# A change to a kernel

A Trainium2 kernel in raw Bass. Each change is traced through the code before it is run; then its result is given, and at the end why.

## The inputs

From the reference program:

~~~python
kernel_name = 'mk_gnn_preln_d2_gnn_r8_c13c04'
~~~

The reference program's inputs, by name, type and shape:

~~~text
x: float32 [6250, 160]
src: int32 [106250]
dst: int32 [106250]
edge_attr_16: float32 [106250, 16]
edge_attr_4: float32 [106250, 4]
edge_attr_8: float32 [106250, 8]
L0_gnn_W1_s: float32 [64, 64]
L0_gnn_W1_v: float32 [32, 32]
L0_gnn_fc_w1: float32 [8, 64]
L0_gnn_fc_b1: float32 [64]
L0_gnn_fc_w2: float32 [64, 192]
L0_gnn_fc_b2: float32 [192]
L0_gnn_W2_s: float32 [96, 96]
L0_gnn_W2_v: float32 [96, 32]
L0_gnn_Wsc_s: float32 [64, 96]
L0_gnn_Wsc_v: float32 [32, 32]
L1_gnn_gamma_s: float32 [64]
L1_gnn_beta_s: float32 [64]
L1_gnn_gamma_v: float32 [32]
L1_gnn_Ws_src: float32 [64, 64]
L1_gnn_Wv_src: float32 [32, 32]
L1_gnn_Ws_dst: float32 [64, 64]
L1_gnn_Wv_dst: float32 [32, 32]
L1_gnn_W_rbf: float32 [16, 224]
L1_gnn_W_alpha: float32 [96, 64]
L1_gnn_alpha_dot: float32 [1, 4, 16]
L1_gnn_Ws_val: float32 [96, 64]
L1_gnn_Wv_val: float32 [128, 32]
L1_gnn_Wg: float32 [64, 32]
L1_gnn_w2_ss: float32 [64]
L1_gnn_w2_sv: float32 [64]
L1_gnn_w2_vs: float32 [32]
L1_gnn_w2_vv0: float32 [32]
L1_gnn_w2_vv1: float32 [32]
L1_gnn_Ws_vlin: float32 [96, 64]
L1_gnn_Wv_vlin: float32 [128, 32]
L1_gnn_Wps: float32 [64, 64]
L1_gnn_Wpv: float32 [32, 32]
~~~

## The kernel

This version passes the check below. Parts that the changes do not touch are left out, as marked.

~~~python
from contextlib import ExitStack
import numpy as np
import concourse.bass as bass
from concourse import mybir
F32 = mybir.dt.float32
I32 = mybir.dt.int32
ALU = mybir.AluOpType
ACT = mybir.ActivationFunctionType
AX = mybir.AxisListType.X
P = 128
N = 6250
E = 106250
S0, V0 = 64, 32
D = S0 + 3 * V0
NB0, HID, WN0 = 8, 64, 2 * S0 + 2 * V0
NB1, WN1 = 16, 2 * S0 + 3 * V0
HEADS, AS, AV = 4, 16, 8
LANES = 4
GE = P * LANES
GROUPS = -(-E // GE)
# ... lines 21 to 27 left out
QW = 352
# ... lines 29 to 33 left out
def sweep(eng, n, step, lag=0, first=None, last=0, unroll=2):
    first = first or unroll
    end = n - last - (n - last) % unroll
    for g in range(first):
        step(g - g % unroll, g % unroll)
    with eng.Fori(first, end - unroll + 1, unroll) as i:
        for par in range(unroll):
            step(i, par)
    for g in range(end, n + lag):
        step(g - g % unroll, g % unroll)
def back(i, par, lag, unroll=2):
    q = (par - lag) % unroll
    return i + (par - lag - q), q
def live(i, par, n):
    return not isinstance(i, int) or 0 <= i + par < n
def landed(i, par, slots, n):
    return i * (16 * n // slots) + (par // slots + 1) * 16 * n
def left(i, par, slots, n):
    return i * (16 * n // slots) + par // slots * 16 * n
def uses(i, n):
    return i * (8 * n) + 16 * n
def wait(eng, sem, val):
    if not isinstance(val, int) or val > 0:
        eng.wait_ge(sem, val)
def bc(ap, shape):
    return ap.to_broadcast(shape)
class Kernel:
    def __init__(self, nc, ctx, a):
        self.nc, self.ctx, self.a = nc, ctx, a
        self.psum = ctx.enter_context(nc.psum_tensor("psum", [P, 8 * 512], F32))
# ... lines 64 to 66 left out
        self.table_src = dram("table_src", [NP, D])
        self.table_dst = dram("table_dst", [NP, D])
# ... lines 69 to 74 left out
        sb = self.sb
        self.ident = sb("ident", [P, P])
# ... lines 77 to 82 left out
    def bank(self, i, n=1):
        return self.psum[:, 512 * i:512 * (i + n)]
    def wait(self, eng, sem, val):
        wait(eng, sem, val)
        if not isinstance(val, int):
            eng.sem_inc(self.s_begin[eng.engine], 1)
    def sb(self, name, shape, dt=F32, ctx=None):
        return (ctx or self.ctx).enter_context(self.nc.sbuf_tensor(name, shape, dt))
    def sem(self, name):
        return self.ctx.enter_context(self.nc.semaphore(name))
class Chain:
    def __init__(self, eng, sem):
        self.eng, self.sem, self.n = eng, sem, 0
# ... lines 96 to 102 left out
        sb = lambda name, shape, dt=F32: k.sb(name, shape, dt, ctx)
# ... lines 104 to 164 left out
    n, done, r = w.shape[0], 0, 0
# ... lines 166 to 173 left out
def node_phase(k, layer):
    nc, a, W = k.nc, k.a, WINDOWS
    L = f"n{layer}_"
    cols = 352 if layer == 0 else 320
    with ExitStack() as ctx:
        sb = lambda name, shape, dt=F32: k.sb(L + name, shape, dt, ctx)
# ... lines 180 to 189 left out
        s_load, s_zero, s_chain = k.sem(L + "load"), k.sem(L + "zero"), k.sem(L + "chain")
# ... lines 191 to 193 left out
        s_store = [k.sem(L + f"store{q}") for q in range(2)]
        turn_ps = [k.bank(0), k.bank(1)]
# ... lines 196 to 198 left out
        with nc.Block() as block:
# ... lines 200 to 233 left out
            def _(pool):
                pool.memset(wt[:, :, :], 0.0).then_inc(s_zero, 1)
                pool.wait_ge(s_ready, 1)
                def copy(i, par):
                    k.wait(pool, s_turn, i + (par - 1))
                    pool.tensor_copy(stage[:, par, :], feat[:, i + par, :] if isinstance(i, int) else
                                     feat[:, bass.ds(i + par, 1), :]).then_inc(s_stage, 1)
                sweep(pool, W, copy)
            @block.tensor
            def _(pe):
                def turn(i, par):
                    pe.wait_ge(s_stage, i + (par + 1))
                    wait(pe, s_turned, (i + (par - 1)) * 2)
                    pe.transpose(turn_ps[par][:, 0:P], stage[:, par, 0:P], k.ident[:, :])
                    pe.transpose(turn_ps[par][0:D - P, P:2 * P], stage[:, par, P:D], k.ident[:, :]).then_inc(s_turn, 1)
# ... lines 249 to 254 left out
                def step(i, par):
                    if live(i, par, W):
                        turn(i, par)
                    j, q = back(i, par, 1)
                    if live(j, q, W):
                        product(j, q)
# ... lines 261 to 263 left out
            def _(act):
# ... lines 265 to 267 left out
                def evacuate(i, par):
                    act.wait_ge(s_turn, i + (par + 1))
                    wait(act, s_prod, i + (par - 1))
                    act.copy(turned[:, par, 0:P], turn_ps[par][:, 0:P]).then_inc(s_turned, 1)
                    act.copy(turned[0:D - P, par, P:2 * P], turn_ps[par][0:D - P, P:2 * P]).then_inc(s_turned, 1)
                sweep(act, W, evacuate)
            @block.vector
            def _(dve):
# ... lines 276 to 287 left out
                def scale_of(x, scratch, lo, hi, inv_n, turn):
                    link(dve.tensor_tensor(scratch[:, :, lo:hi], x[:, :, lo:hi], x[:, :, lo:hi], ALU.mult))
                    link(dve.tensor_reduce(rstd, scratch[:, :, lo:hi], AX, ALU.add))
                    dve.tensor_scalar(stat[:, 2, :], rstd, inv_n, EPS, ALU.mult, ALU.add).then_inc(s_std_in, 1)
                    dve.wait_ge(s_std_out, turn)
                    link(dve.reciprocal(rstd, stat[:, 3, :]))
                if layer == 0:
                    dve.wait_ge(s_load, 16)
# ... lines 296 to 300 left out
                else:
# ... lines 302 to 305 left out
                    dve.wait_ge(s_load, 48)
# ... lines 307 to 327 left out
                def emit(i, par):
                    dve.wait_ge(s_prod, i + (par + 1))
                    wait(dve, s_store[par], i * (8 * n_store))
# ... lines 331 to 337 left out
def layer0_update(k):
    nc, a, W = k.nc, k.a, WINDOWS
    with ExitStack() as ctx:
        sb = lambda name, shape, dt=F32: k.sb("u_" + name, shape, dt, ctx)
# ... lines 342 to 349 left out
        turn_ps = [k.bank(0), k.bank(1)]
# ... lines 351 to 357 left out
        with nc.Block() as block:
# ... lines 359 to 371 left out
            def _(pe):
                def turn(i, par):
                    pe.wait_ge(s_sums[par], uses(i, 1))
                    wait(pe, s_turned, i + (par - 1))
                    for c in range(4):
                        m = min(P, AGG0 - c * P)
                        ins = pe.transpose(turn_ps[par][0:m, c * P:(c + 1) * P], sums[:, par, c * P:c * P + m], k.ident[:, :])
                    ins.then_inc(s_turn, 1)
                def product(i, par):
                    pe.wait_ge(s_turned, i + (par + 1))
                    wait(pe, s_out, i + (par - 1))
                    for c in range(4):
                        m = min(P, AGG0 - c * P)
                        ins = pe.matmul(prod_ps[par][:, 0:192], turned[0:m, par, c * P:(c + 1) * P], wt[0:m, c, :],
                                        start=(c == 0), stop=(c == 3))
                    ins.then_inc(s_prod, 1)
                def step(i, par):
                    if live(i, par, W):
                        turn(i, par)
                    j, q = back(i, par, 1)
                    if live(j, q, W):
                        product(j, q)
# ... lines 394 to 396 left out
            def _(act):
                def evacuate(i, par):
                    act.wait_ge(s_turn, i + (par + 1))
                    wait(act, s_prod, i + (par - 1))
                    act.copy(turned[:, par, 0:384], turn_ps[par][:, 0:384])
                    act.copy(turned[0:AGG0 - 384, par, 384:512], turn_ps[par][0:AGG0 - 384, 384:512]).then_inc(s_turned, 1)
# ... lines 403 to 406 left out
            def _(dve):
# ... lines 408 to 417 left out
                def add(i, par):
                    dve.wait_ge(s_prod, i + (par + 1))
                    j = bass.ds(i + par, 1)
                    dve.tensor_tensor(k.selfc[:, j, :], k.selfc[:, j, :],
                                      prod_ps[par][:, 0:192].rearrange("p (a n) -> p a n", a=1), ALU.add).then_inc(s_out, 1)
# ... lines 423 to 430 left out
def edges0(k):
    nc, a = k.nc, k.a
    U = 4
    with ExitStack() as ctx:
        sb = lambda name, shape, dt=F32: k.sb("e0_" + name, shape, dt, ctx)
        fc1, b1 = sb("fc1", [NB0, HID]), sb("b1", [HID, 1])
        fc2 = sb("fc2", [HID + 1, WN0])
        idx, dst = sb("idx", [P, U, LANES], I32), sb("dst", [P, U, LANES], I32)
# ... lines 439 to 446 left out
        msg = sb("msg", [P, 2, LANES, AGG0])
        acc = sb("acc", [P, 2, AGG0])
        names = ["weights", "ones", "hid", "hidS", "wps", "vec", "agg", "acc", "x0", "far"]
        s_weights, s_ones, s_hid, s_hidS, s_wps, s_vec, s_agg, s_acc, s_x0, s_far = [k.sem("e0_" + n) for n in names]
        s_load = [k.sem(f"e0_load{q}") for q in range(U)]
# ... lines 452 to 454 left out
        w_ps = [k.bank(q, 2).rearrange("p (l n) -> p l n", l=LANES) for q in (1, 3)]
# ... lines 456 to 458 left out
        with nc.Block() as block:
            @block.sync
            def _(sp):
# ... lines 462 to 465 left out
                def load(i, par):
                    g = sp.value_load(k.step_group[0:1, bass.ds(i + par, 1)], min_val=0, max_val=GROUPS - 1)
                    k.wait(sp, s_gather[par], left(i, par, U, 4))
                    k.wait(sp, s_vec, (i + (par - U + 1)) * NV)
                    k.wait(sp, s_far, (i + (par - U + 1)) * NF)
                    k.wait(sp, s_hid, i + (par - U + 1))
                    for t, name in ((idx, "src_g"), (dst, "dst_g"), (sh, "ea6_g")):
                        out = t[:, par, :, :].rearrange("p l c -> p (l c)") if name == "ea6_g" else t[:, par, :]
                        sp.dma_start(out, a[name][bass.ds(g * P, P), :]).then_inc(s_load[par], 16)
                    sp.dma_start(embed[:, par, :], a["ea8_g"][bass.ds(g * NB0, NB0), :]).then_inc(s_load[par], 16)
# ... lines 476 to 479 left out
                def step(i, par):
                    if live(i, par, STEPS):
                        load(i, par)
                    j, q = back(i, par, 5, U)
                    if live(j, q, STEPS):
                        flush(j, q)
# ... lines 486 to 489 left out
            def _(pool):
                pool.memset(hid[HID:HID + 1, :, :], 1.0).then_inc(s_ones, 1)
                def gather(i, par):
                    k.wait(pool, s_load[par], landed(i, par, U, 4))
                    k.wait(pool, s_vec, (i + (par - U + 1)) * NV)
# ... lines 495 to 502 left out
            def _(pe):
                def hidden(i, par):
                    pe.wait_ge(s_load[par], landed(i, par, U, 4))
                    wait(pe, s_hidS, i + par)
                    pe.matmul(hid_ps[0:HID, :], fc1[:, :], embed[:, par, :], start=True, stop=True).then_inc(s_hid, 1)
                def weights(i, par):
                    pe.wait_ge(s_hidS, i + (par + 1))
                    wait(pe, s_vec, (i + (par - 1)) * NV)
                    for lane in range(LANES):
                        ins = pe.matmul(w_ps[par % 2][:, lane, 0:WN0], hid[:, par % 2, lane * P:(lane + 1) * P], fc2[:, :],
                                        start=True, stop=True)
                    ins.then_inc(s_wps, 1)
                def sums(i, par):
                    pe.wait_ge(s_vec, (i + (par + 1)) * NV)
                    pe.wait_ge(s_far, (i + (par + 1)) * NF)
                    wait(pe, s_acc, i + (par - 1))
                    for lane in range(LANES):
                        ins = pe.matmul(agg_ps[par % 2][:, 0:AGG0], sel[:, par % 2, lane, :], msg[:, par % 2, lane, :],
                                        start=(lane == 0), stop=(lane == LANES - 1))
                    ins.then_inc(s_agg, 1)
                def step(i, par):
                    if live(i, par, STEPS):
                        hidden(i, par)
                    j, q = back(i, par, 1, U)
                    if live(j, q, STEPS):
                        weights(j, q)
                    j, q = back(i, par, 3, U)
                    if live(j, q, STEPS):
                        sums(j, q)
# ... lines 532 to 535 left out
            def _(act):
# ... lines 537 to 541 left out
                def times_y0(i, par):
                    act.wait_ge(s_load[par], landed(i, par, U, 4))
                    act.wait_ge(s_gather[par], landed(i, par, U, 4))
                    wait(act, s_vec, (i + (par - 1)) * NV)
                    for lane in range(LANES):
                        act.mul(x0[:, par % 2, lane, :], xg[:, par, lane, :], sh[:, par, lane, 0:1]).then_inc(s_x0, 1)
                def far_lanes(i, par):
                    act.wait_ge(s_vec, (i + par) * NV + 2)
# ... lines 550 to 554 left out
                def step(i, par):
                    j, q = back(i, par, 2, U)
                    if live(j, q, STEPS):
                        times_y0(j, q)
                    j, q = back(i, par, 3, U)
                    if live(j, q, STEPS):
                        far_lanes(j, q)
                    if live(i, par, STEPS):
                        silu(i, par)
                sweep(act, STEPS, step, 3, unroll=U)
            @block.vector
            def _(dve):
                def messages(i, par):
                    done = Count(dve, s_vec, i + par, NV)
                    t = par % 2
                    dve.wait_ge(s_load[par], landed(i, par, U, 4))
                    dve.wait_ge(s_gather[par], landed(i, par, U, 4))
# ... lines 572 to 595 left out
                def step(i, par):
                    if live(i, par, STEPS):
                        messages(i, par)
                    j, q = back(i, par, 2, U)
                    if live(j, q, STEPS):
                        add_sums(j, q)
                sweep(dve, STEPS, step, 2, unroll=U)
def accumulate(k, dve, s_agg, s_acc, s_flush, acc, agg_ps, width):
    def add_sums(i, par):
        t = par % 2
        dve.wait_ge(s_agg, i + (par + 1))
        wait(dve, s_flush[t], left(i, par, 2, 1))
# ... lines 608 to 610 left out
        else:
            dve.scalar_tensor_tensor(acc[:, t, :], acc[:, 1 - t, :], k.step_keep[:, bass.ds(i + par, 1)],
                                     agg_ps[t][:, 0:width], ALU.mult, ALU.add).then_inc(s_acc, 1)
    return add_sums
class Count:
    def __init__(self, eng, sem, item, per):
        self.eng, self.sem, self.item, self.per, self.n = eng, sem, item, per, 0
    def __call__(self, ins):
        self.n += 1
        assert self.n <= self.per
        ins.then_inc(self.sem, 1)
    def at(self, n):
        self.eng.wait_ge(self.sem, self.item * self.per + n)
    def last(self):
# ... lines 625 to 631 stand in the diff
        ws_val, ws_val_t, wg = sb("ws_val", [96, S0]), sb("ws_val_t", [S0, 96]), sb("wg", [S0, V0])
        adot = sb("adot", [P, HEADS * AS])
        w1a, w1b, w1c = sb("w1a", [96, 164]), sb("w1b", [P, P]), sb("w1c", [P, P])
        w2a, w2b, w2c = sb("w2a", [96, D]), sb("w2b", [P, 192]), sb("w2c", [P, 192])
        c2a, c2b, c2c = sb("c2a", [96, 1]), sb("c2b", [P, 1]), sb("c2c", [P, 1])
# ... lines 637 to 643 stand in the diff
        cross_a, cross_b = [sb(f"cross_a{q}", [P, LANES, 96]) for q in range(2)], [sb(f"cross_b{q}", [P, LANES, 96]) for q in range(2)]
        dot2, dot = [sb(f"dot2{q}", [P, LANES, V0]) for q in range(2)], sb("dot", [P, LANES, V0])
        q1, q2 = sb("q1", [P, 2, LANES, QW]), sb("q2", [P, 2, LANES, QW])
        t1, t2 = sb("t1", [P, 3, GE]), sb("t2", [P, 3, GE])
        gate = sb("gate", [P, 2, LANES, V0])
        absa, lin = sb("absa", [P, 2, LANES, HEADS * AS]), sb("lin", [P, 2, LANES, HEADS])
        w_lin = sb("w_lin", [96, HEADS * AS])
        headsum = sb("headsum", [P, LANES, HEADS])
# ... lines 652 to 672 stand in the diff
        Wsv, Wvv, Wvs, Wvl = a["L1_gnn_Ws_val"], a["L1_gnn_Wv_val"], a["L1_gnn_Ws_vlin"], a["L1_gnn_Wv_vlin"]
        col = lambda name: a["L1_gnn_" + name].rearrange("(n a) -> n a", a=1)
        def head_cols(ap, lo, n):
            return ap[:, 0:D].rearrange("p (h n) -> p h n", h=HEADS)[:, :, lo:lo + n]
        def weight_loads():
            by_head = lambda w, n: w.rearrange("p (h n) -> p h n", h=HEADS)
            yield w_rbf[:, :], a["L1_gnn_W_rbf"]
            yield ws_val[:, :], Wsv
# ... lines 681 to 687 stand in the diff
            yield w1c[0:32, 64:96], Wvv[S0:96, :]
            for c in range(3):
                yield w1c[32 + 32 * c:64 + 32 * c, 32 * c:32 * c + 32], Wvv[96:P, :]
            yield head_cols(w2a[:, :], 0, AS), by_head(Wvs, AS)
            yield w2b[0:S0, D:192], Wvl[0:S0, :]
            for c in range(2):
                yield head_cols(w2b[64 + 32 * c:96 + 32 * c, :], AS + AV * c, AV), by_head(Wvl[S0:96, :], AV)
            yield head_cols(w2c[0:32, :], AS + 2 * AV, AV), by_head(Wvl[S0:96, :], AV)
# ... lines 696 to 706 left out
        with nc.Block() as block:
            @block.sync
            def _(sp):
                sp.wait_ge(s_zero, 5)
                n = 0
                for t, w in weight_loads():
                    sp.dma_start(t, w).then_inc(s_weights, 16)
                    n += 16
# ... lines 715 to 721 stand in the diff
                    k.wait(sp, s_sy0, (g - U + 1) * LANES)
                    sp.dma_start(idx_s[:, par, :], a["src_g"][bass.ds(g * P, P), :]).then_inc(s_load[par], 16)
                    sp.dma_start(idx_d[:, par, :], a["dst_g"][bass.ds(g * P, P), :]).then_inc(s_load[par], 16)
                    sp.dma_start(y[:, par, :, :].rearrange("p l c -> p (l c)"),
                                 a["ea6_g"][bass.ds(g * P, P), :]).then_inc(s_load[par], 16)
# ... lines 727 to 737 stand in the diff
                    j, q = back(i, par, 4, U)
# ... lines 739 to 767 stand in the diff
                    j, q = back(i, par, 1, U)
                    if live(j, q, GROUPS):
                        destinations(j, q)
                sweep(pool, GROUPS, step, 1, unroll=U)
# ... lines 772 to 778 stand in the diff
                def radial(i, par):
                    pe.wait_ge(s_load[par], landed(i, par, U, 4))
                    wait(pe, s_tp1, (i + par) * K1)
                    for lane in range(LANES):
# ... lines 783 to 820 stand in the diff
                    wait(pe, s_copied, g)
                    for lane in range(LANES):
                        e = slice(lane * P, (lane + 1) * P)
                        pe.matmul(out_ps[:, lane, 0:192], t2[:, 1, e], w2b[:, :], start=True, stop=False)
                        pe.matmul(out_ps[:, lane, 0:D], t2[0:96, 0, e], w2a[:, :], start=False, stop=False,
                                  skip_group_check=True)
# ... lines 827 to 856 stand in the diff
                    wait(act, s_turn2, (g - 1) * 3)
# ... lines 858 to 865 stand in the diff
                def vectors_y0(i, par):
                    g, t = i + par, par % 2
                    act.wait_ge(s_mid, g * KM + GATED)
# ... lines 869 to 907 stand in the diff
                    r = slice(32 + 32 * c, 64 + 32 * c)
                    link(dve.tensor_scalar(w1c[r, :], w1c[r, :], 1.0 / R2, None, ALU.mult))
                    link(dve.tensor_scalar(c2c[r, :], c2c[r, :], 1.0 / R2, None, ALU.mult))
# ... lines 911 to 917 left out
                three = lambda ap: bc(one(ap), [P, LANES, 3, V0])
                ys = lambda t, lo, n: bc(t[:, :, lo:lo + n].rearrange("p l (c a) -> p l c a", a=1), [P, LANES, n, V0])
                def products(done, v, y, h):
                    a, b = cross_a[h], cross_b[h]
                    done(dve.tensor_tensor(two(a[:, :, 0:64]), two(v[:, :, 32:96]), ys(y, 3, 2), ALU.mult))
                    done(dve.tensor_tensor(one(a[:, :, 64:96]), one(v[:, :, 0:32]), ys(y, 5, 1), ALU.mult))
                    done(dve.tensor_tensor(one(b[:, :, 0:32]), one(v[:, :, 64:96]), ys(y, 2, 1), ALU.mult))
                    done(dve.tensor_tensor(two(b[:, :, 32:96]), two(v[:, :, 0:64]), ys(y, 3, 2), ALU.mult))
                    done(dve.tensor_tensor(vy[h][:, :, :, :], comp(v), ys(y, 1, 3), ALU.mult))
# ... lines 927 to 935 stand in the diff
                    done(dve.tensor_tensor(cross_a[0][:, :, :], cross_a[0][:, :, :], cross_b[0][:, :, :], ALU.subtract))
                    wait(dve, s_turn1, (g - 1) * 3)
                    dve.wait_ge(s_w, g + 1)
                    done.at(5)
                    done(dve.tensor_tensor(dot2[0][:, :, :], vy[0][:, :, 0, :], vy[0][:, :, 1, :], ALU.add))
# ... lines 941 to 944 left out
                    dve.wait_ge(s_msg0, (g + 1) * LANES)
                    done(dve.tensor_tensor(q[:, :, 0:S0], w[:, :, 0:S0], msg0[:, t, :, 0:S0], ALU.mult))
                    done.at(9)
                    done(dve.tensor_tensor(q[:, :, S0:96], w[:, :, 160:192], dot[:, :, :], ALU.mult))
                    done(dve.tensor_tensor(comp(q[:, :, 160:256]), three(w[:, :, 128:160]), comp(msg0[:, t, :, S0:D]), ALU.mult))
                    assert done.n == K1, done.n
                def middle(i, par):
                    g, t = i + par, par % 2
# ... lines 953 to 958 stand in the diff
                    done(dve.tensor_tensor(weighed[:, :, :], absa[:, t],
                                           bc(adot[:, :].rearrange("p (a n) -> p a n", a=1), [P, LANES, HEADS * AS]), ALU.mult))
                    done(dve.tensor_copy(y_late[:, t], yy[:, :, 1:4]))
                    done.at(1)
                    done(dve.tensor_tensor(comp(v), sxy[:, :, :, :], comp(vec_ps[:, :, 0:96]), ALU.add))
                    assert done.n == READ
                    done.at(2)
                    done(dve.tensor_reduce(headsum[:, :, :], weighed[:, :, :].rearrange("p l (h s) -> p l h s", h=HEADS),
                                           AX, ALU.add))
# ... lines 968 to 976 stand in the diff
                    done(dve.tensor_tensor(q[:, :, 256:352], cross_a[1][:, :, :], cross_b[1][:, :, :], ALU.subtract))
                    done.at(12)
                    done(dve.tensor_tensor(dot2[1][:, :, :], vy[1][:, :, 0, :], vy[1][:, :, 1, :], ALU.add))
                    done.at(14)
                    done(dve.tensor_tensor(q[:, :, S0:96], dot2[1][:, :, :], vy[1][:, :, 2, :], ALU.add))
                    assert done.n == KM, done.n
                def post(i, par):
                    g, t = i + par, par % 2
                    done = Count(dve, s_post, g, KP)
# ... lines 986 to 1006 stand in the diff
    with ExitStack() as ctx:
        sb = lambda name, shape, dt=F32: k.sb("sm_" + name, shape, dt, ctx)
        lg, run, top = sb("lg", [P, CH, HEADS]), sb("run", [P, CH, HEADS]), sb("top", [P, CH, HEADS])
# ... lines 1010 to 1016 left out
        s_load, s_chain, s_pe, s_ends = k.sem("sm_load"), k.sem("sm_chain"), k.sem("sm_pe"), k.sem("sm_ends")
# ... lines 1018 to 1020 left out
        with nc.Block() as block:
            @block.sync
            def _(sp):
                sp.dma_start(lg[:, :, :].rearrange("p n h -> p (n h)"), flat(k.logits)).then_inc(s_load, 16)
                for t, off in ((cur[:, :], 1), (near[:, 0, :], 0), (near[:, 1, :], 2)):
                    sp.dma_start(t, edge[off:off + EP].rearrange("(p n) -> p n", p=P)).then_inc(s_load, 16)
# ... lines 1027 to 1030 left out
            def _(pe):
                for d in range(2):
                    pe.wait_ge(s_ends, 2 * d + 1)
                    pe.transpose(k.bank(0)[0:HEADS, 0:P], ends[:, 0:HEADS], k.ident[:, :])
                    pe.transpose(k.bank(0)[0:HEADS, P:2 * P], ends[:, HEADS:2 * HEADS], k.ident[:, :]).then_inc(s_pe, 1)
                    pe.wait_ge(s_ends, 2 * d + 2)
                    pe.transpose(k.bank(1)[:, 0:HEADS], hand[:, :], k.ident[0:HEADS, 0:HEADS]).then_inc(s_pe, 1)
# ... lines 1038 to 1042 left out
            def _(dve):
                link = Chain(dve, s_chain)
                dve.wait_ge(s_load, 64)
# ... lines 1046 to 1072 left out
def sums1(k):
    nc, a = k.nc, k.a
    with ExitStack() as ctx:
        sb = lambda name, shape, dt=F32: k.sb("s1_" + name, shape, dt, ctx)
        dst = sb("dst", [P, 2, LANES], I32)
# ... lines 1078 to 1083 left out
        s_vec, s_agg, s_acc = k.sem("s1_vec"), k.sem("s1_agg"), k.sem("s1_acc")
        s_load = [k.sem(f"s1_load{q}") for q in range(2)]
# ... lines 1086 to 1088 left out
        with nc.Block() as block:
            @block.sync
            def _(sp):
                def load(i, par):
                    g = sp.value_load(k.step_group[0:1, bass.ds(i + par, 1)], min_val=0, max_val=GROUPS - 1)
                    k.wait(sp, s_vec, (i + (par - 1)) * NV)
                    sp.dma_start(dst[:, par, :], a["dst_g"][bass.ds(g * P, P), :]).then_inc(s_load[par], 16)
                    sp.dma_start(ex[:, par, :, :].rearrange("p l h -> p (l h)"),
                                 k.weights_e.rearrange("(q l) h -> q (l h)", l=LANES)[bass.ds(g * P, P), :]).then_inc(s_load[par], 16)
                    sp.dma_start(value[:, par, :, :].rearrange("p l d -> p (l d)"),
                                 k.values.rearrange("(q l) d -> q (l d)", l=LANES)[bass.ds(g * P, P), :]).then_inc(s_load[par], 16)
# ... lines 1100 to 1103 left out
                def step(i, par):
                    if live(i, par, STEPS):
                        load(i, par)
                    j, q = back(i, par, 2)
                    if live(j, q, STEPS):
                        flush(j, q)
# ... lines 1110 to 1113 left out
            def _(pe):
                def sums(i, par):
                    pe.wait_ge(s_vec, (i + (par + 1)) * NV)
                    wait(pe, s_acc, i + (par - 1))
                    for lane in range(LANES):
                        ins = pe.matmul(agg_ps[par][:, 0:AGG1], sel[:, par, lane, :], rhs[:, par, lane, :],
                                        start=(lane == 0), stop=(lane == LANES - 1))
                    ins.then_inc(s_agg, 1)
                sweep(pe, STEPS, sums)
            @block.vector
            def _(dve):
                def weigh(i, par):
                    done = Count(dve, s_vec, i + par, NV)
                    dve.wait_ge(s_load[par], uses(i, 3))
# ... lines 1128 to 1137 left out
                def step(i, par):
                    if live(i, par, STEPS):
                        weigh(i, par)
                    j, q = back(i, par, 1)
                    if live(j, q, STEPS):
                        add_sums(j, q)
                sweep(dve, STEPS, step, 1)
def output(k):
    nc, a, W = k.nc, k.a, WINDOWS
    with ExitStack() as ctx:
        sb = lambda name, shape, dt=F32: k.sb("o_" + name, shape, dt, ctx)
# ... lines 1149 to 1155 left out
        s_stage, s_turn, s_turned, s_prod, s_out = [k.sem("o_" + n) for n in ("stage", "turn", "turned", "prod", "out")]
        s_store = [k.sem(f"o_store{q}") for q in range(2)]
        turn_ps, prod_ps = [k.bank(0), k.bank(1)], [k.bank(2), k.bank(3)]
        n_dma = 17 * 16
        with nc.Block() as block:
# ... lines 1161 to 1164 left out
            def _(sp):
# ... lines 1166 to 1174 left out
                def store(i, par):
# ... lines 1176 to 1178 left out
                    sp.dma_start(a["out"][bass.ds(g * P, m), :], outb[0:m, par, :]).then_inc(s_store[par], 16)
                sweep(sp, W, store)
                sp.wait_ge(s_store[0], 16 * ((W + 1) // 2))
                sp.wait_ge(s_store[1], 16 * (W // 2))
            @block.tensor
            def _(pe):
                def turn(i, par):
                    pe.wait_ge(s_stage, i + (par + 1))
                    wait(pe, s_turned, (i + (par - 1)) * 2)
                    pe.transpose(turn_ps[par][:, 0:P], stage[:, par, 0:P], k.ident[:, :])
                    pe.transpose(turn_ps[par][0:D - P, P:2 * P], stage[:, par, P:D], k.ident[:, :]).then_inc(s_turn, 1)
# ... lines 1190 to 1195 left out
                def step(i, par):
                    if live(i, par, W):
                        turn(i, par)
                    j, q = back(i, par, 1)
                    if live(j, q, W):
                        product(j, q)
# ... lines 1202 to 1204 left out
            def _(act):
                def evacuate(i, par):
                    act.wait_ge(s_turn, i + (par + 1))
                    wait(act, s_prod, i + (par - 1))
                    act.copy(turned[:, par, 0:P], turn_ps[par][:, 0:P]).then_inc(s_turned, 1)
                    act.copy(turned[0:D - P, par, P:2 * P], turn_ps[par][0:D - P, P:2 * P]).then_inc(s_turned, 1)
                sweep(act, W, evacuate)
            @block.vector
            def _(dve):
# ... lines 1214 to 1224 left out
                def emit(i, par):
                    dve.wait_ge(s_prod, i + (par + 1))
                    wait(dve, s_store[par], i * 8)
# ... lines 1228 to 1230 left out
                    dve.tensor_tensor(outb[:, par, S0:D].rearrange("p (a m c) -> p a c m", a=1, c=3),
                                      prod_ps[par][:, S0:D].rearrange("p (a c m) -> p a c m", a=1, c=3),
                                      k.resid[:, j, S0:D].rearrange("p a (c m) -> p a c m", c=3), ALU.add).then_inc(s_out, 1)
                def step(i, par):
                    if live(i, par, W):
                        scale(i, par)
                    j, q = back(i, par, 1)
                    if live(j, q, W):
                        emit(j, q)
# ... lines 1240 to 1254 left out
def kernel(**inputs):
# ... lines 1256 to 1262 left out
    src = _np.pad(lay(inputs["src"]), (0, pad))
    dst = _np.pad(lay(inputs["dst"]), (0, pad), constant_values=N)
# ... lines 1265 to 1284 left out
~~~

## The check

Each version is built for the chip and then run in the instruction-level simulator with its race detector on. The run must end, and the outputs must be finite and agree with the reference within bounds. A version can fail by a data race, a semaphore race, a deadlock, NaN or inf, wrong values, a read of memory that it has not written, or a refusal by the build. The simulator fills memory that was never written with NaN and refuses most reads of bytes that still belong to an earlier tile.

## Change 1, to the kernel above

~~~diff
--- before.py
+++ after.py
@@ -625,7 +625,7 @@
         self.at(self.n)
 def edges1(k):
     nc, a = k.nc, k.a
-    U = 4
+    U, SLOTS = 8, 4
     with ExitStack() as ctx:
         sb = lambda name, shape, dt=F32: k.sb("e1_" + name, shape, dt, ctx)
         w_rbf = sb("w_rbf", [NB1, WN1])
@@ -637,7 +637,7 @@
         idx_s, idx_d = sb("idx_s", [P, U, LANES], I32), sb("idx_d", [P, U, LANES], I32)
         y = sb("y", [P, U, LANES, 6])
         rbf = sb("rbf", [NB1, U, GE])
-        msg = sb("msg", [P, U, LANES, D])
+        msg = sb("msg", [P, SLOTS, LANES, D])
         msg0 = sb("msg0", [P, 2, LANES, D])
         y_late = sb("y_late", [P, 2, LANES, 3])
         vy = [sb(f"vy{q}", [P, LANES, 3, V0]) for q in range(2)]
@@ -652,21 +652,22 @@
         weighed = sb("weighed", [P, LANES, HEADS * AS])
         val = sb("val", [P, 2, LANES, 96])
         sxy, sxy_late = sb("sxy", [P, LANES, 3, V0]), sb("sxy_late", [P, LANES, 3, V0])
-        outv = sb("outv", [P, U, LANES, 192])
-        outl = sb("outl", [P, U, LANES, HEADS])
+        outv = sb("outv", [P, SLOTS, LANES, 192])
+        outl = sb("outl", [P, SLOTS, LANES, HEADS])
         names = ["zero", "weights", "chain", "pre", "wg", "ready", "w", "tp1", "mid", "post", "turn1", "turned1", "turn2",
-                 "turned2", "val", "sig", "sy0", "prod2", "copied", "msg0", "vy0"]
+                 "turned2", "val", "sig", "sy0", "prod2", "copied", "msg0", "vy0", "vec"]
         (s_zero, s_weights, s_chain, s_pre, s_wg, s_ready, s_w, s_tp1, s_mid, s_post, s_turn1, s_turned1, s_turn2,
-         s_turned2, s_val, s_sig, s_sy0, s_prod2, s_copied, s_msg0, s_vy0) = [k.sem("e1_" + n) for n in names]
+         s_turned2, s_val, s_sig, s_sy0, s_prod2, s_copied, s_msg0, s_vy0, s_vec) = [k.sem("e1_" + n) for n in names]
         s_load = [k.sem(f"e1_load{q}") for q in range(U)]
-        s_src = [k.sem(f"e1_src{q}") for q in range(U)]
-        s_dst = [k.sem(f"e1_dst{q}") for q in range(U)]
-        s_store = [k.sem(f"e1_store{q}") for q in range(U)]
+        s_src = [k.sem(f"e1_src{q}") for q in range(SLOTS)]
+        s_dst = [k.sem(f"e1_dst{q}") for q in range(SLOTS)]
+        s_store = [k.sem(f"e1_store{q}") for q in range(SLOTS)]
         w_ps = k.bank(0, 2).rearrange("p (l n) -> p l n", l=LANES)
-        turn_ps = k.bank(2)
-        val_ps = k.bank(3, 2).rearrange("p (l n) -> p l n", l=LANES)
+        turn_ps = [k.bank(2), k.bank(3)]
+        val_ps = k.bank(4).rearrange("p (l n) -> p l n", l=LANES)
         vec_ps = k.bank(5).rearrange("p (l n) -> p l n", l=LANES)
         out_ps = k.bank(6, 2).rearrange("p (l n) -> p l n", l=LANES)
+        ALPHA = 192
         K1, KM, KP = 13, 15, 4
         READ, GATED = 4, 6
         CHUNKS = ((0, 96), (96, P), (224, P))
@@ -681,7 +682,7 @@
             yield wg[:, :], a["L1_gnn_Wg"]
             yield adot[:, :], a["L1_gnn_alpha_dot"].rearrange("a h s -> a (h s)").to_broadcast([P, HEADS * AS])
             yield w1a[:, 0:S0], Wsv
-            yield w1a[:, 96:160], a["L1_gnn_W_alpha"]
+            yield w1a[:, 100:164], a["L1_gnn_W_alpha"]
             yield w1b[0:S0, 96:P], Wvv[0:S0, :]
             yield w1b[64:96, 0:32], Wvv[S0:96, :]
             yield w1b[96:P, 32:64], Wvv[S0:96, :]
@@ -715,7 +716,7 @@
                 assert n == n_weights, n
                 def load(i, par):
                     g = i + par
-                    k.wait(sp, s_dst[par], left(i, par, U, 4))
+                    k.wait(sp, s_dst[par % SLOTS], left(i, par - SLOTS, SLOTS, 4))
                     k.wait(sp, s_w, g - U + 1)
                     k.wait(sp, s_mid, (g - U + 1) * KM)
                     k.wait(sp, s_vy0, (g - U + 1) * LANES)
@@ -727,11 +728,12 @@
                     sp.dma_start(rbf[:, par, :], a["ea16_g"][bass.ds(g * NB1, NB1), :]).then_inc(s_load[par], 16)
                 def store(i, par):
                     g = i + par
+                    slot = par % SLOTS
                     k.wait(sp, s_post, (g + 1) * KP)
                     sp.dma_start(k.values.rearrange("(q l) d -> q l d", l=LANES)[bass.ds(g * P, P), :, :],
-                                 outv[:, par, :, 0:D]).then_inc(s_store[par], 16)
+                                 outv[:, slot, :, 0:D]).then_inc(s_store[slot], 16)
                     sp.dma_start(k.logits.rearrange("(q l) h -> q (l h)", l=LANES)[bass.ds(g * P, P), :],
-                                 outl[:, par, :, :].rearrange("p l h -> p (l h)")).then_inc(s_store[par], 16)
+                                 outl[:, slot, :, :].rearrange("p l h -> p (l h)")).then_inc(s_store[slot], 16)
                 def step(i, par):
                     if live(i, par, GROUPS):
                         load(i, par)
@@ -739,29 +741,31 @@
                     if live(j, q, GROUPS):
                         store(j, q)
                 sweep(sp, GROUPS, step, 4, unroll=U)
-                for q in range(U):
-                    sp.wait_ge(s_store[q], 32 * (GROUPS // U))
+                for q in range(SLOTS):
+                    sp.wait_ge(s_store[q], 32 * (GROUPS // SLOTS))
             @block.gpsimd
             def _(pool):
                 for t in (w1b, w1c, w2a, w2b, w2c):
                     pool.memset(t[:, :], 0.0).then_inc(s_zero, 1)
                 def sources(i, par):
                     k.wait(pool, s_load[par], landed(i, par, U, 4))
-                    k.wait(pool, s_tp1, (i + (par - U + 1)) * K1)
-                    k.wait(pool, s_msg0, (i + (par - U + 1)) * LANES)
+                    slot = par % SLOTS
+                    k.wait(pool, s_tp1, (i + (par - SLOTS + 1)) * K1)
+                    k.wait(pool, s_msg0, (i + (par - SLOTS + 1)) * LANES)
                     for lane in range(LANES):
                         pool.indirect_dma_start(
-                            out=msg[:, par, lane, :], out_offset=None, in_=k.table_src[:, :],
+                            out=msg[:, slot, lane, :], out_offset=None, in_=k.table_src[:, :],
                             in_offset=bass.IndirectOffsetOnAxis(ap=idx_s[:, par, lane:lane + 1], axis=0),
-                        ).then_inc(s_src[par], 16)
+                        ).then_inc(s_src[slot], 16)
                 def destinations(i, par):
-                    k.wait(pool, s_src[par], landed(i, par, U, 4))
+                    slot = par % SLOTS
+                    k.wait(pool, s_src[slot], landed(i, par, SLOTS, 4))
                     for lane in range(LANES):
                         pool.indirect_dma_start(
-                            out=msg[:, par, lane, :], out_offset=None, in_=k.table_dst[:, :],
+                            out=msg[:, slot, lane, :], out_offset=None, in_=k.table_dst[:, :],
                             in_offset=bass.IndirectOffsetOnAxis(ap=idx_d[:, par, lane:lane + 1], axis=0),
                             compute_op=ALU.add,
-                        ).then_inc(s_dst[par], 16)
+                        ).then_inc(s_dst[slot], 16)
                 def step(i, par):
                     if live(i, par, GROUPS):
                         sources(i, par)
@@ -772,7 +776,7 @@
             @block.tensor
             def _(pe):
                 pe.wait_ge(s_weights, n_weights)
-                pe.transpose(turn_ps[0:S0, 0:96], ws_val[:, :], k.ident[0:96, 0:96]).then_inc(s_pre, 1)
+                pe.transpose(turn_ps[0][0:S0, 0:96], ws_val[:, :], k.ident[0:96, 0:96]).then_inc(s_pre, 1)
                 pe.wait_ge(s_wg, 1)
                 pe.matmul(val_ps[0:96, 0, 0:V0], ws_val_t[:, :], wg[:, :], start=True, stop=True).then_inc(s_pre, 1)
                 pe.wait_ge(s_ready, 1)
@@ -783,38 +787,52 @@
                         ins = pe.matmul(w_ps[:, lane, 0:WN1], rbf[:, par, lane * P:(lane + 1) * P], w_rbf[:, :],
                                         start=True, stop=True)
                     ins.then_inc(s_w, 1)
-                def turn(src, chunk, sem):
+                def turn(src, chunk, bank, sem):
                     lo, m = CHUNKS[chunk]
                     for lane in range(LANES):
-                        ins = pe.transpose(turn_ps[0:m, lane * P:(lane + 1) * P], src[:, lane, lo:lo + m], k.ident[:, :])
+                        ins = pe.transpose(turn_ps[bank][0:m, lane * P:(lane + 1) * P], src[:, lane, lo:lo + m],
+                                           k.ident[:, :])
                     ins.then_inc(sem, 1)
-                def turn_first(i, par):
+                def turn_first(i, par, chunk):
                     g = i + par
                     pe.wait_ge(s_tp1, (g + 1) * K1)
-                    wait(pe, s_turned2, (g - 1) * 3)
-                    for c in range(3):
-                        wait(pe, s_turned1, g * 3 + c)
-                        turn(q1[:, par % 2], c, s_turn1)
-                def turn_second(i, par):
+                    if chunk < 2:
+                        wait(pe, s_turned2, (g - 2) * 3 + chunk + 2)
+                    else:
+                        pe.wait_ge(s_turned1, g * 3 + 1)
+                    turn(q1[:, par % 2], chunk, chunk % 2, s_turn1)
+                def turn_second(i, par, chunk):
                     g = i + par
                     pe.wait_ge(s_mid, (g + 1) * KM)
                     pe.wait_ge(s_vy0, (g + 1) * LANES)
                     pe.wait_ge(s_sy0, (g + 1) * LANES)
-                    pe.wait_ge(s_turned1, min(g + 2, GROUPS) * 3 if isinstance(g, int) else (g + 2) * 3)
-                    for c in range(3):
-                        wait(pe, s_turned2, g * 3 + c)
-                        turn(q2[:, par % 2], c, s_turn2)
+                    if chunk < 2:
+                        last = isinstance(g, int) and g == GROUPS - 1
+                        pe.wait_ge(s_turned1, GROUPS * 3 if last else (g + 1) * 3 + chunk + 2)
+                        if last:
+                            pe.wait_ge(s_turned2, (GROUPS - 1) * 3)
+                    else:
+                        pe.wait_ge(s_turned2, g * 3 + 1)
+                    turn(q2[:, par % 2], chunk, (chunk + 1) % 2, s_turn2)
                 def values(i, par):
+                    g = i + par
+                    pe.wait_ge(s_turned1, g * 3 + 1)
+                    wait(pe, s_sig, g * 4)
+                    for lane in range(LANES):
+                        e = slice(lane * P, (lane + 1) * P)
+                        pe.matmul(val_ps[:, lane, 0:100], t1[0:96, 0, e], w1a[:, 0:100], start=True, stop=True)
+                        ins = pe.matmul(out_ps[:, lane, ALPHA:ALPHA + 64], t1[0:96, 0, e], w1a[:, 100:164],
+                                        start=True, stop=True)
+                    ins.then_inc(s_val, 1)
+                def vectors(i, par):
                     g = i + par
                     pe.wait_ge(s_turned1, (g + 1) * 3)
                     wait(pe, s_mid, (g - 1) * KM + READ)
-                    wait(pe, s_sig, g * 4)
                     for lane in range(LANES):
                         e = slice(lane * P, (lane + 1) * P)
-                        pe.matmul(val_ps[:, lane, 0:164], t1[0:96, 0, e], w1a[:, :], start=True, stop=True)
                         pe.matmul(vec_ps[:, lane, :], t1[:, 1, e], w1b[:, :], start=True, stop=False)
                         ins = pe.matmul(vec_ps[:, lane, :], t1[:, 2, e], w1c[:, :], start=False, stop=True)
-                    ins.then_inc(s_val, 1)
+                    ins.then_inc(s_vec, 1)
                 def outputs(i, par):
                     g = i + par
                     pe.wait_ge(s_turned2, (g + 1) * 3)
@@ -827,30 +845,36 @@
                         ins = pe.matmul(out_ps[:, lane, 0:192], t2[:, 2, e], w2c[:, :], start=False, stop=True)
                     ins.then_inc(s_prod2, 1)
                 def step(i, par):
-                    if live(i, par, GROUPS):
-                        turn_first(i, par)
-                    j, q = back(i, par, -1, U)
-                    if not isinstance(j, int) or j + q < GROUPS:
-                        radial(j, q)
-                    if live(i, par, GROUPS):
+                    this, (j, q), (n, r) = live(i, par, GROUPS), back(i, par, 1, U), back(i, par, -1, U)
+                    if this:
+                        turn_first(i, par, 0)
+                        turn_first(i, par, 1)
+                    if not isinstance(n, int) or n + r < GROUPS:
+                        radial(n, r)
+                    if this:
+                        turn_first(i, par, 2)
                         values(i, par)
-                    j, q = back(i, par, 1, U)
                     if live(j, q, GROUPS):
-                        turn_second(j, q)
+                        turn_second(j, q, 0)
+                        turn_second(j, q, 1)
+                    if this:
+                        vectors(i, par)
+                    if live(j, q, GROUPS):
+                        turn_second(j, q, 2)
                         outputs(j, q)
                 radial(0, 0)
                 sweep(pe, GROUPS, step, 1, last=U, unroll=U)
             @block.scalar
             def _(act):
                 act.wait_ge(s_pre, 1)
-                act.copy(ws_val_t[:, :], turn_ps[0:S0, 0:96]).then_inc(s_wg, 1)
-                def evacuate(i, par, dst, turn_sem, turned_sem):
+                act.copy(ws_val_t[:, :], turn_ps[0][0:S0, 0:96]).then_inc(s_wg, 1)
+                def evacuate(i, par, dst, bank, turn_sem, turned_sem):
                     g = i + par
                     for c, (lo, m) in enumerate(CHUNKS):
                         act.wait_ge(turn_sem, g * 3 + (c + 1))
                         if c == 0:
-                            wait(act, s_val if dst is t1 else s_prod2, g)
-                        act.copy(dst[0:m, c, :], turn_ps[0:m, :]).then_inc(turned_sem, 1)
+                            wait(act, s_vec if dst is t1 else s_prod2, g)
+                        act.copy(dst[0:m, c, :], turn_ps[(bank + c) % 2][0:m, :]).then_inc(turned_sem, 1)
                 def gates(i, par):
                     g, t = i + par, par % 2
                     act.wait_ge(s_val, g + 1)
@@ -858,8 +882,8 @@
                     wait(act, s_mid, (g - 1) * KM)
                     act.activation(q2[:, t, :, 96:160], val_ps[:, :, 0:S0], ACT.Sigmoid).then_inc(s_sig, 1)
                     act.activation(gate[:, t], val_ps[:, :, S0:96], ACT.Sigmoid).then_inc(s_sig, 1)
-                    act.activation(absa[:, t], val_ps[:, :, 96:160], ACT.Abs).then_inc(s_sig, 1)
-                    act.copy(lin[:, t], val_ps[:, :, 160:164]).then_inc(s_sig, 1)
+                    act.activation(absa[:, t], out_ps[:, :, ALPHA:ALPHA + 64], ACT.Abs).then_inc(s_sig, 1)
+                    act.copy(lin[:, t], val_ps[:, :, 96:100]).then_inc(s_sig, 1)
                     act.wait_ge(s_sig, (g + 1) * 4)
                     for lane in range(LANES):
                         act.mul(q2[:, t, lane, 0:S0], q2[:, t, lane, 96:160], y[:, par, lane, 0:1]).then_inc(s_sy0, 1)
@@ -869,39 +893,41 @@
                     for lane in range(LANES):
                         act.mul(q2[:, t, lane, 160:256], val[:, t, lane, :], y[:, par, lane, 0:1]).then_inc(s_vy0, 1)
                 def messages_y0(i, par):
-                    act.wait_ge(s_dst[par], landed(i, par, U, 4))
+                    act.wait_ge(s_load[par], landed(i, par, U, 4))
+                    act.wait_ge(s_dst[par % SLOTS], landed(i, par, SLOTS, 4))
                     wait(act, s_tp1, (i + (par - 1)) * K1)
                     for lane in range(LANES):
-                        act.mul(msg0[:, par % 2, lane, :], msg[:, par, lane, :], y[:, par, lane, 0:1]).then_inc(s_msg0, 1)
+                        act.mul(msg0[:, par % 2, lane, :], msg[:, par % SLOTS, lane, :], y[:, par, lane, 0:1]).then_inc(s_msg0, 1)
                 def copy_out(i, par):
                     act.wait_ge(s_prod2, i + (par + 1))
-                    wait(act, s_store[par], left(i, par, U, 2))
-                    act.copy(outv[:, par, :, :], out_ps[:, :, 0:192]).then_inc(s_copied, 1)
-                def step(i, par):
-                    if live(i, par, GROUPS):
-                        evacuate(i, par, t1, s_turn1, s_turned1)
-                    j, q = back(i, par, 1, U)
+                    wait(act, s_store[par % SLOTS], left(i, par, SLOTS, 2))
+                    act.copy(outv[:, par % SLOTS, :, :], out_ps[:, :, 0:192]).then_inc(s_copied, 1)
+                def step(i, par):
+                    this, (j, q), (o, r) = live(i, par, GROUPS), back(i, par, 1, U), back(i, par, 2, U)
+                    if this:
+                        evacuate(i, par, t1, 0, s_turn1, s_turned1)
+                    if live(o, r, GROUPS):
+                        copy_out(o, r)
                     if live(j, q, GROUPS):
                         vectors_y0(j, q)
-                    if live(i, par, GROUPS):
+                    if this:
                         gates(i, par)
-                    p, r = back(i, par, -1, U)
-                    if not isinstance(p, int) or p + r < GROUPS:
-                        messages_y0(p, r)
                     if live(j, q, GROUPS):
-                        evacuate(j, q, t2, s_turn2, s_turned2)
-                        copy_out(j, q)
+                        evacuate(j, q, t2, 1, s_turn2, s_turned2)
+                    n, r = back(i, par, -1, U)
+                    if not isinstance(n, int) or n + r < GROUPS:
+                        messages_y0(n, r)
                 messages_y0(0, 0)
-                sweep(act, GROUPS, step, 1, last=U, unroll=U)
+                sweep(act, GROUPS, step, 2, last=U, unroll=U)
             @block.vector
             def _(dve):
                 link = Chain(dve, s_chain)
                 dve.wait_ge(s_weights, n_weights)
                 dve.wait_ge(s_pre, 2)
                 link(dve.tensor_copy(w1a[:, S0:96], val_ps[0:96, 0, 0:V0]))
-                link(dve.tensor_tensor(w_lin[:, :], w1a[:, 96:160], adot[0:96, :], ALU.mult))
+                link(dve.tensor_tensor(w_lin[:, :], w1a[:, 100:164], adot[0:96, :], ALU.mult))
                 link(dve.tensor_scalar(w_lin[:, :], w_lin[:, :], 0.6, None, ALU.mult))
-                link(dve.tensor_reduce(w1a[:, 160:164], w_lin[:, :].rearrange("p (h s) -> p h s", h=HEADS), AX, ALU.add))
+                link(dve.tensor_reduce(w1a[:, 96:100], w_lin[:, :].rearrange("p (h s) -> p h s", h=HEADS), AX, ALU.add))
                 link(dve.tensor_scalar(adot[:, :], adot[:, :], 0.4, None, ALU.mult))
                 link(dve.tensor_scalar(w1a[S0:96, :], w1a[S0:96, :], 1.0 / R3, None, ALU.mult))
                 for c in range(3):
@@ -927,9 +953,9 @@
                 def first(i, par):
                     g, t = i + par, par % 2
                     done = Count(dve, s_tp1, g, K1)
-                    m, yy, q, w = msg[:, par], y[:, par], q1[:, t], w_ps
+                    m, yy, q, w = msg[:, par % SLOTS], y[:, par], q1[:, t], w_ps
                     dve.wait_ge(s_load[par], landed(i, par, U, 4))
-                    dve.wait_ge(s_dst[par], landed(i, par, U, 4))
+                    dve.wait_ge(s_dst[par % SLOTS], landed(i, par, SLOTS, 4))
                     wait(dve, s_tp1, g * K1)
                     products(done, m[:, :, S0:D], yy, 0)
                     done.at(4)
@@ -953,6 +979,7 @@
                     done = Count(dve, s_mid, g, KM)
                     yy, q, v = y[:, par], q2[:, t], val[:, t]
                     dve.wait_ge(s_sig, (g + 1) * 4)
+                    dve.wait_ge(s_vec, g + 1)
                     wait(dve, s_mid, g * KM)
                     wait(dve, s_vy0, (g - 1) * LANES)
                     done(dve.tensor_tensor(sxy[:, :, :, :], three(vec_ps[:, :, 96:P]), ys(yy, 1, 3), ALU.mult))
@@ -968,9 +995,9 @@
                     done.at(4)
                     done(dve.tensor_tensor(comp(v), comp(v), three(gate[:, t]), ALU.mult))
                     assert done.n == GATED
-                    wait(dve, s_store[par], left(i, par, U, 2))
+                    wait(dve, s_store[par % SLOTS], left(i, par, SLOTS, 2))
                     done.at(5)
-                    done(dve.tensor_tensor(outl[:, par, :, :], headsum[:, :, :], lin[:, t], ALU.add))
+                    done(dve.tensor_tensor(outl[:, par % SLOTS, :, :], headsum[:, :, :], lin[:, t], ALU.add))
                     done.at(6)
                     products(done, v, yy, 1)
                     done.at(11)
@@ -986,21 +1013,21 @@
                     dve.wait_ge(s_copied, g + 1)
                     wait(dve, s_post, g * KP)
                     dve.wait_ge(s_mid, (g + 1) * KM)
-                    done(dve.tensor_tensor(sxy_late[:, :, :, :], three(outv[:, par, :, D:192]), ys(y_late[:, t], 0, 3), ALU.mult))
+                    done(dve.tensor_tensor(sxy_late[:, :, :, :], three(outv[:, par % SLOTS, :, D:192]), ys(y_late[:, t], 0, 3), ALU.mult))
                     done.at(1)
                     for c in range(3):
                         lo = AS + AV * c
-                        o = outv[:, par, :, 0:D].rearrange("p l (h n) -> p l h n", h=HEADS)[:, :, :, lo:lo + AV]
+                        o = outv[:, par % SLOTS, :, 0:D].rearrange("p l (h n) -> p l h n", h=HEADS)[:, :, :, lo:lo + AV]
                         done(dve.tensor_tensor(o, o, sxy_late[:, :, c, :].rearrange("p l (h n) -> p l h n", h=HEADS), ALU.add))
                 def step(i, par):
                     if live(i, par, GROUPS):
                         first(i, par)
+                    j, q = back(i, par, 1, U)
+                    if live(j, q, GROUPS):
+                        middle(j, q)
                     j, q = back(i, par, 2, U)
                     if live(j, q, GROUPS):
                         post(j, q)
-                    j, q = back(i, par, 1, U)
-                    if live(j, q, GROUPS):
-                        middle(j, q)
                 sweep(dve, GROUPS, step, 2, unroll=U)
 def softmax_weights(k):
     nc, a = k.nc, k.a
~~~

### Trace

1. Hunks in order.
- `U, SLOTS = 8, 4`: `idx_s`, `idx_d`, `y`, `rbf` and `s_load` get 8 slots; `msg`, `outv`, `outl`, `s_src`, `s_dst` and `s_store` keep 4.
- New semaphore `s_vec`.
- PSUM: `turn_ps` is banks 2 and 3, `val_ps` is bank 4 alone, `vec_ps` bank 5, and `out_ps` banks 6 and 7 also takes alpha at columns 192:256.
- `w1a`: alpha moves to 100:164 and lin to 96:100.
- SP: load and store waits are re-indexed.
- Pool: source and destination gathers go by slot.
- PE: turns are split by chunk and bank; `values` and `vectors` are separate; the step is reordered.
- ACT: `copy_out` lags by 2 and the step is reordered.
- DVE: slots, a wait on `s_vec`, and `middle` before `post`.

2. Sizes. GROUPS = ceil(106250/512) = 208, with 26 trips of 8 and 52 uses per slot. The final wait is 32*52 on each `s_store`, which matches. `rbf` grows by 8192 bytes per partition, `y` by 384 and the indices by 128. The total depends on persistent tensors left out, so it cannot be formed. `k.sem` allocates on the kernel's context and five more are taken; the full count is also not printed.

3. Does `left(i, par - SLOTS, SLOTS, 4)` name the right use? For g=8 it is 128-64=64, group 0's destinations on slot 0. For g=12 it is 128+0, group 4's. For g=0..7 it is at most 0 and is skipped. Group 8 overwrites the indices of group 0, so the value is right.

4. Can two groups mix on `s_dst[0]` or `s_src[0]`? Group 4's `sources` waits for `s_tp1` at 13 and `s_msg0` at 4. `first(0)` waited for `s_dst[0]` at 64, and that gather waited for `s_src[0]` at 64. Group 4's increments therefore come after group 0's are complete. For g=8, `landed(8,0,4,4)` = 128+64 = 192, the third use.

5. Output slots. `copy_out(4)` and `middle(4)` wait for `s_store[0]` at 32, group 0's two stores. SP issues store(0) after load(4), which has no positive wait. In steady state store(g) follows load(g+4), which needs only group g-4, so no cycle forms.

6. Turn banks, middle trip g. `turn_first(g,0)` writes bank 2, last used by chunk 1 of second(g-2), and waits for `s_turned2` at 3(g-2)+2. Chunk 1 writes bank 3 and waits for 3(g-2)+3. Chunk 2 writes bank 2 and waits for `s_turned1` at 3g+1. Second(g-1) chunk 0 goes to bank 3 behind 3g+2, chunk 1 to bank 2 behind 3g+3, chunk 2 to bank 3 behind `s_turned2` at 3(g-1)+1. ACT's `(bank + c) % 2` reads the same banks.

7. Turn edges. At g=1 the `s_turned2` waits are -1 and 0 and vanish, while banks 2 and 3 hold first(0). The preceding `vectors(0)` has waited for `s_turned1` at 3, which closes it. At g=0 the setup transpose in bank 2 is closed by `pe.wait_ge(s_wg, 1)`. For group 207, chunk 0 waits for 624 and also for `s_turned2` at 621, covering second(206).

8. Columns. A lane of `val_ps` has 128 columns and uses 100. A lane of `out_ps` has 256, and 192+64 fits. Matmul outputs stay within one bank. `w1a[:, 100:164]` is loaded before `w_lin` reads it, and 96:100 is written by the reduce. The alpha matmuls' `start=True` clears bits in banks 6 and 7, but in PE order no `outputs` group is open then, so no accumulation is lost.

9. Who else accesses banks 6 and 7 while `values(g)` writes alpha there? Before those matmuls PE has `pe.wait_ge(s_turned1, g * 3 + 1)` and `wait(pe, s_sig, g * 4)`. The second orders the alpha read of `gates(g-1)`. The whole-row reader is `act.copy(outv[...], out_ps[:, :, 0:192])`, now at lag 2.

10. Take g=2. ACT step 2 runs `evacuate(2)`, then `copy_out(0)`, then `vectors_y0(1)` and `gates(2)`. Its first evacuation raises `s_turned1` to 7, and PE may pass into `values(2)` at that value. `copy_out(0)` comes only after the other two evacuations. Nothing so far orders it before the alpha matmuls.

11. Could another wait order them? `outputs` waits for `s_copied` at its own g, so PE's last such wait before `values(2)` is in outputs(0), value 0 and skipped. `turn_first(2)` needs `s_tp1` at 39 from `first(2)`, which precedes `post(0)`, the DVE reader of `s_copied` at 1. `s_turned2` at 3 is from ACT step 1. No path from `copy_out(0)` reaches `values(2)`.

12. The opposite order? `copy_out(0)` waits for `s_prod2` at 1, from outputs(0) in PE step 1. The evacuation before it waits for `s_turn1` at 9, raised by `turn_first(2,2)`, which PE issues before `values(2)`. `s_val` is waited for only in `gates(2)`, after the copy. So neither order is enforced. The columns are disjoint (0:192 against 192:256), yet the banks and all partitions are the same. The Trainium skill's "PSUM — Partial Sum Buffer" says a TensorE write and a ScalarE read in one bank and quadrant collide even at disjoint columns. The copy covers both banks and eight matmuls write them, right where ACT finishes chunk 2, so overlap is plausible on every trip from g=2.

13. Other side of the alias: `outputs(g-1)` against the alpha read of `gates(g)`. `outputs` waits for `s_turned2` at 3g, made by ACT after `gates(g)` in its strict FIFO. That one is ordered.

14. `vec_ps`: `vectors(g)` waits for `s_mid` at (g-1)*15+4, after both reads of `middle(g-1)`; `middle` waits for `s_vec` at g+1. For `t1`, the next evacuation waits for `s_vec`, which follows `values` in PE order. `y_late`: `post(g-2)` reads it and waits for that op through `done.at(1)` before `middle(g)` rewrites it.

15. Progress. In step g PE needs mid(g-1) and vy0(g-1). DVE gives the first after sig and vec of step g-1; ACT gives the second after evacuate(g) and copy_out(g-2), whose product exists from PE step g-1. `gates(g)` needs values(g), issued before the second turns. `messages_y0(g+1)` needs only first(g). No cycle appears, tail included.

16. Weighing: slots, turn banks and progress hold up. The open fault is `values(g)` writing banks 6 and 7 beside `copy_out(g-2)`, unordered both ways from g=2. The expected report is a data race by PSUM bank conflict; the remaining doubt is whether the checker counts disjoint columns of one bank and whether the timings meet.

Verdict before the run: it fails with a data race (chance of passing: 21 in 100).

### Result

The version failed with a data race.

~~~text
PsumBankConflict: PSUM bank conflict (core 0): Activation READ(psum) and the earlier PE WRITE(psum) both use PSUM bank 6, partitions 0-31, and nothing orders them: the earlier instruction is PE instruction #3202 and engine Activation is only synchronized with PE instructions through #3198.
Prior Instruction I-3626 :  PE Matmult out=[dt.float32@psum_set+3520:[[4096, 128], [1, 64]]] in=[dt.float32@e1_w1a_set+100:[[164, 96], [1, 64]], dt.float32@e1_t1_set+128:[[1536, 96], [1, 128]]] start_tensor_calc=True stop_tensor_calc=True tile_size=(128, 128) tile_position=(0, 0) 
Current Instruction I-5691 : ACT TensorCopy wait:S[e1_prod2]>=1 out=[dt.float32@e1_outv_set:[[3072, 128], [1, 768]]] in=[dt.float32@psum_set+3072:[[4096, 128], [256, 4], [1, 192]]]  update:S[e1_copied]++1
~~~

## Trying a fix

Steps 9 to 12 found this. PE #3202 is `values(2)`'s lane 1 alpha matmul: 3520 = 3072 + 256 + 192. Activation's copy, waiting for `s_prod2` at 1, is `copy_out(0)`, synchronized only through #3198. `values(g)` must wait for `copy_out(g-2)`: `s_copied` at g - 1.

~~~diff
--- before.py
+++ after.py
@@ -819,4 +819,5 @@
                     pe.wait_ge(s_turned1, g * 3 + 1)
                     wait(pe, s_sig, g * 4)
+                    wait(pe, s_copied, g - 1)
                     for lane in range(LANES):
                         e = slice(lane * P, (lane + 1) * P)
~~~

The wait puts every `copy_out(g-2)` before the alpha matmuls of `values(g)`. No cycle forms: the copy needs all three first turns of g and `outputs(g-2)`, which PE issues earlier. The next `s_copied` increment needs `outputs(g-1)`, which PE issues after this wait, so the count is not raced. Groups 0 and 1 skip it. Space is unchanged. A fault hidden behind the first, perhaps in left-out lines, is the main risk; passing is likely. Chance of passing: 86 in 100.

The patched version passed the check.

The pass confirms the missing edge and shows no second fault in the check; the patched version was not run on a chip. The patch cures the fault. It gives up the overlap of `copy_out(g-2)` with `values(g)`, the `val_ps` matmuls included, though they need no such wait. Moving `copy_out` ahead of `evacuate` in ACT's `step` would likely order the pair too (not run).

## Why change 1 failed

The Trainium skill's PSUM page decides: a TensorE write and a ScalarE read in one bank and quadrant collide even at disjoint columns. Before the change alpha lay in `val_ps`, so only `outputs` wrote `out_ps`, and its `wait(pe, s_copied, g)` covered each copy. The change also put `copy_out(g-2)` behind `evacuate(g)` on ACT, so the wait of `values(g)` on `s_turned1` at 3g+1 does not cover that copy. Where the two accesses overlap in time, a chip raises the `PSUM_COLLISION` error and the colliding read mostly returns wrong data.

The trace in hindsight. Steps 9 to 12 decided it: no wait in either direction, with disjoint columns no defence.

Step 12 is false in "eight matmuls write them": `values` issues eight matmuls, but only four, one alpha per lane, write banks 6 and 7, two in each; the other four write `val_ps`. The finding stands.

Step 15 is false in "`messages_y0(g+1)` needs only `first(g)`": for group g+1 the wait on `s_tp1` is g*13, which `first(g-1)` completes, and the function also waits for its load and its destination gathers. The wait is weaker on `first` than the step says, and the load and the gathers wait only for compute of groups before g, so its finding of no cycle stands.

The result settles step 16's doubt: the checker counts disjoint columns of one bank, and its message rests on the missing order, not on the timings. Step 2 left the SBUF total and semaphore count open on left-out lines; the patched version, with the same allocations, shows that both fit. The trace named no second fault, and the patched version's run showed none.

To carry over. When a change moves an access, such as a matmul output, into spare columns of a PSUM bank, list every other engine's access to that bank in the same 32-partition quadrants, including those moved to a later lag, and require that a wait or a chain of waits orders each pair even where the columns are disjoint.
